# A change to a kernel

A Trainium2 kernel in raw Bass. Each change is traced through the code before it is run; then its result is given, and at the end why.

## The inputs

From the reference program:

~~~python
kernel_name = 'mk_adaln_ffn_d1_seqx_r4_d3d012'
_drawn_inputs = setup_inputs
def setup_inputs(seed: int=0):
    np.random.seed(seed)
    _w = jnp.asarray
    def _rec_inputs():
        import jax
        import jax.numpy as jnp
        _rk = jax.random.key(seed)
        x = -1.394e-06 + 0.9999 * jax.random.normal(jax.random.fold_in(_rk, 1), (4, 512, 512), jnp.float32)
        _lenS = 512 - jax.random.randint(jax.random.fold_in(_rk, 7), (4,), 0, max(1, 512 // 4) + 1, jnp.int32)
        _lenS2 = 512 - jax.random.randint(jax.random.fold_in(_rk, 8), (4,), 0, max(1, 512 // 4) + 1, jnp.int32)
        cond_2048 = -0.00499425 + 1.0058 * jax.random.normal(jax.random.fold_in(_rk, 11), (4, 512), jnp.float32)
        return (x, cond_2048)
    x, cond_2048 = _rec_inputs()
    def _L0_cond_setup():
        import jax, jax.numpy as jnp
        import numpy as np
        B, T, D = (16, 128, 512)
        key = jax.random.key(seed)
        k0, k1, k2, k3 = jax.random.split(key, 4)
        scale = 1.0 / np.sqrt(D)
        return {'initial_state': jax.random.normal(k0, (B, D), jnp.float32), 'inputs': jax.random.normal(k1, (B, T, D), jnp.float32), 'W_ih': jax.random.normal(k2, (D, 3 * D), jnp.float32) * scale, 'W_hh': jax.random.normal(k3, (D, 3 * D), jnp.float32) * scale, 'b_ih': jnp.zeros((3 * D,), jnp.float32), 'b_hh': jnp.zeros((3 * D,), jnp.float32)}
    _L0_cond_all = _L0_cond_setup()
    _L0_cond_in = {k: v for k, v in _L0_cond_all.items() if k in ('W_ih', 'W_hh', 'b_ih', 'b_hh')}
    del _L0_cond_all
    def _L0_ffn_setup():
        import jax, jax.numpy as jnp
        import numpy as np
        B, T, D, E, H = (4, 512, 512, 4, 2048)
        TOPK = 2
        CAPACITY_FACTOR = 1
        key = jax.random.key(seed)
        k0, k1, k2, k3 = jax.random.split(key, 4)
        x = jax.random.normal(k0, (B, T, D), dtype=jnp.float32)
        Wg = jax.random.normal(k1, (D, E), dtype=jnp.float32) * 0.02
        bg = jnp.zeros((E,), dtype=jnp.float32)
        W1 = jax.random.normal(k2, (E, D, H), dtype=jnp.float32) * (1.0 / np.sqrt(D))
        W2 = jax.random.normal(k3, (E, H, D), dtype=jnp.float32) * (1.0 / np.sqrt(H))
        return {'x': x, 'Wg': Wg, 'bg': bg, 'W1': W1, 'W2': W2}
    _L0_ffn_all = _L0_ffn_setup()
    _L0_ffn_in = {k: v for k, v in _L0_ffn_all.items() if k in ('Wg', 'bg', 'W1', 'W2')}
    del _L0_ffn_all
    return {'x': x, 'cond_2048': cond_2048, 'L0_cond_W_ih': _L0_cond_in['W_ih'], 'L0_cond_W_hh': _L0_cond_in['W_hh'], 'L0_cond_b_ih': _L0_cond_in['b_ih'], 'L0_cond_b_hh': _L0_cond_in['b_hh'], 'L0_ffn_Wg': _L0_ffn_in['Wg'], 'L0_ffn_bg': _L0_ffn_in['bg'], 'L0_ffn_W1': _L0_ffn_in['W1'], 'L0_ffn_W2': _L0_ffn_in['W2']}
def setup_inputs(seed=0):
    import zlib
    import numpy as np
    out = dict(_drawn_inputs(seed))
    spreads = {'L0_cond_b_ih': (0.0, 0.1), 'L0_cond_b_hh': (0.0, 0.1), 'L0_ffn_bg': (0.0, 0.1)}
    factors = {'cond_2048': 3.948}
    for name, (base, spread) in spreads.items():
        noise = np.random.default_rng([zlib.crc32(name.encode()), seed]).standard_normal(out[name].shape)
        drawn = base * np.exp(spread * noise) if base else spread * noise
        out[name] = jnp.asarray(drawn.astype(out[name].dtype))
    for name, factor in factors.items():
        out[name] = (out[name] * factor).astype(out[name].dtype)
    return out
~~~

## The kernel

This version passes the check below. Parts that the changes do not touch are left out, as marked.

~~~python
from contextlib import ExitStack
import numpy as np
import concourse.bass as bass
from concourse import mybir
ALU = mybir.AluOpType
ACT = mybir.ActivationFunctionType
AX = mybir.AxisListType
RMAX = bass.bass_isa.ReduceOp.max
F32 = mybir.dt.float32
F16 = mybir.dt.float16
BF16 = mybir.dt.bfloat16
I32 = mybir.dt.int32
P = 128
SEG = 16
BURN = 8
ROUGH = 20
FILLED = 24
# ... lines 18 to 24 stand in the diff
    NB, T, D = x.shape
    N = NB * T
    E, _, H = w1.shape
    CAP = N // E
    L = T // SEG
    COLS = NB * SEG
    KD = D // P
    KH = H // P
    NT = N // P
    NG = CAP // P
    ROW = D + E
    GCOLS = 512
# ... lines 37 to 42 stand in the diff
            return ctx.enter_context(nc.sbuf_tensor(name, shape, dt))
        def sem(name):
            return ctx.enter_context(nc.semaphore(name))
        ps = ctx.enter_context(nc.psum_tensor("ps", [P, 8, 512], F32))
# ... lines 47 to 50 left out
        gi = big[:, :].rearrange("p (n j g c) -> p n j g c", n=NC_, j=KD, g=3)
        CHUNK_GI = 3 * KD * GCOLS
        gi_rz = big[:, :].bitcast(F16).rearrange("p (n j q) -> p n j q", n=NC_, j=KD)[:, :, :, 0:4 * GCOLS].rearrange(
# ... lines 54 to 71 left out
        CHUNKS, CHUNK = 4, WM // 4
        whh_parts = wa[:, 0:KD * 3 * D].bitcast(F16).rearrange("p (k i m) -> p k i m", k=KD, i=2)
# ... lines 74 to 89 left out
        rz = gru_tmp(2 * KD * COLS).rearrange("p (j g c) -> p j g c", j=KD, g=2)
        rn = gru_tmp(KD * COLS).rearrange("p (j c) -> p j c", j=KD)
# ... lines 92 to 97 stand in the diff
        ocand_s = ocand[:, :, :].rearrange("p j (b s) -> p j b s", s=SEG)
        halves = sb("halves", [P, 2, KD, 2, COLS], F16)
        halves_s = halves[:, :, :, :, :].rearrange("p d k i (b s) -> p d k i b s", s=SEG)
        diag = sb("diag", [P, 2, P], BF16)
# ... lines 102 to 108 left out
        before = sb("before", [P, P], BF16)
# ... lines 110 to 112 left out
        bhh = sb("bhh", [P, 12])
        bsum = sb("bsum", [P, 12])
# ... lines 115 to 128 stand in the diff
        un_y = sb("un_y", [P, 1])
        un_gates = sb("un_gates", [P, 1])
        gates_scale = sb("gates_scale", [P, 1])
        bhn_s = sb("bhn_s", [P, KD])
        neg_scale = sb("neg_scale", [P, 1])
# ... lines 134 to 154 left out
        idx_out = sb("idx_out", [P, NG], I32)
        p_out = sb("p_out", [P, NG])
# ... lines 157 to 165 stand in the diff
            gathered tok_turned tokT_ready ffn1_mm hid_ready ffn2_mm y_ready scattered latched w_peak w_peak_all w_scaled w_high w_low prep hid_made hid_high y_scaled tok_high
            tables sp_waited pool_waited dve_waited pe_waited act_waited pool_consts""".split()
        S = {name: sem(name) for name in names}
# ... lines 169 to 171 left out
        S["x_loaded"] = [sem(f"x_loaded_{n}") for n in range(NC_)]
# ... lines 173 to 175 left out
        w_src = {W1: w1.rearrange("e (c p) h -> e p c h", p=P),
                 W2: w2.rearrange("e (c k p) d -> e p c k d", p=P, c=CHUNKS)}
        rows_dst = hs_rows.rearrange("(c n v) d -> v c n d", v=2, c=COLS)
        ROWS_B = 4
        HIGH, LOW = 0, 1
# ... lines 181 to 206 stand in the diff
            return KD * (i - ROUGH)
        MADE_ROUND, STEPS_ROUND = KD * (L + 1), KD * L
        FIRST = BURN + L
        MADE_F, LOWS_F, STEPS_F = made(FIRST), lows(FIRST), KD * FIRST
        @block.sync
        def _(sp):
            sp.dma_start(x_first, x_t[:, CHUNK_ORDER[0], :, :]).then_inc(S["x_loaded"][0], 16)
# ... lines 214 to 216 left out
            sp.dma_start(xT[:, 1, :, :], x_t[:, CHUNK_ORDER[1], :, :]).then_inc(S["x_loaded"][1], 16)
# ... lines 218 to 224 left out
            def load(which, e, fetched):
                for c in range(CHUNKS):
# ... lines 227 to 230 left out
                    src = w_src[which][bass.ds(e, 1), :, c]
                    if which == W1:
                        src = src.rearrange("o p h -> (o p) h")
                    else:
                        src = src.rearrange("o p k d -> (o p) k d")
# ... lines 236 to 245 left out
            with sp.Fori(1, E) as e:
                load(W1, e, 2 * e)
                load(W2, e, 2 * e + 1)
            sp.wait_ge(S["out_init"], 16)
            sp.wait_ge(S["rows_stored"], 32 * (NT // ROWS_B))
            sp.wait_ge(S["scattered"], 16 * NG * E)
# ... lines 252 to 261 stand in the diff
                if m % 4 == 0:
                    pe.wait_ge(S["wih_loaded"][m // 4], 16)
                for k in range(KD):
                    mm = pe.matmul(ps[:, 4 + m % 4, :], wih_sb[:, k, m * P:(m + 1) * P], x_first[:, k, :],
                                   start=(k == 0), stop=(k == KD - 1))
                mm.then_inc(S["gi_mm"], 1)
            def fill(first, last):
                for n in range(first, last):
                    q = n // GI_MMS
                    tile, left = 12 + n // (KD * 3), n % (KD * 3)
                    k, product = divmod(left, 3)
                    w, t = PRODUCTS[product]
                    m = TILES[tile][1]
                    if left == 0:
                        if n % GI_MMS == 0:
                            pe.wait_ge(S["wih_split"], KD)
                            pe.wait_ge(S["x_split"], KD * (q + 1))
                        bank_free(tile)
                    mm = pe.matmul(ps[:, 4 + tile % 4, :], wih_parts[:, w, k, m * P:(m + 1) * P],
# ... lines 281 to 342 stand in the diff
                gates_rough(i % 2, i)
            pe.wait_ge(S["whh_ready"], WHH_PIECES)
            for i in range(ROUGH, FIRST + L):
                if i < FILLED:
                    fill(FILL_STEP * i, FILL_STEP * i + FILL_STEP)
                if i == ROUGH:
                    pe.wait_ge(S["gi_low"], 8 * 3)
# ... lines 350 to 357 stand in the diff
                        for u in range(2):
                            done = KD * STEPS_C * c + 4 * u
                            gates(u, c, bass.ds(2 * COLS * i + u * COLS, COLS), base + 8 * i + done,
                                  low_base + 8 * i + done, steps + 8 * i + done)
            def any_apart(count):
                pe.wait_ge(S["worst_ready"], count)
                pe.matmul(ps[0:1, 4, 0:1], worst[:, 2:3], ones[:, 0:1], start=True, stop=True).then_inc(S["worst_mm"], 1)
            any_apart(1)
            pe.wait_ge(S["flag_ready"], 1)
            pe.sem_inc(S["pe_waited"], 1)
# ... lines 368 to 381 left out
            for n in range(NT):
# ... lines 383 to 385 left out
                for k in range(KD):
                    mm = pe.matmul(turn_ps[:, n % 4, k // 2, k % 2, :], states_of(n, k), turn[:, k, :], start=True, stop=True)
                mm.then_inc(S["turned"], 1)
            with pe.Fori(0, SEARCH_PASSES) as i:
                pe.wait_ge(S["above_ready"], i + 1)
                for n in range(NT):
                    mm = pe.matmul(ps[:, 6, 0:E * NCAND], onesb[:, :], above[:, n, :, :].rearrange("p e c -> p (e c)"),
# ... lines 393 to 425 left out
            def expert(e, last):
# ... lines 427 to 439 left out
                for g in range(NG):
                    if g >= 2:
                        pe.wait_ge(S["y_ready"], NG * e + g - 1)
                    for k in range(KH):
                        if g == 0:
                            pe.wait_ge(S["hid_ready"], KH * e + k + 1)
                        for n, (w, h) in enumerate(PRODUCTS):
                            mm = pe.matmul(ps[:, 2 + g % 2, :], hid[:, h, k, g * P:(g + 1) * P], w2p[:, w, k, :],
# ... lines 448 to 457 left out
        def _(act):
# ... lines 459 to 464 left out
            act.activation(worst[:, 3:4], ones[:, 0:1], ACT.Sigmoid).then_inc(S["tables"], 1)
            act.wait_ge(S["tables"], 1)
            act.wait_ge(S["bias_ready"], 1)
            def wih_high(k):
                act.activation(wih_parts[:, HIGH, k, :], wih_sb[:, k, :], ACT.Copy,
                               scale=scale[:, WIH:WIH + 1]).then_inc(S["wih_high"], 1)
            def whh_high(k):
                act.activation(whh_parts[:, k, HIGH, :], whh_sb[:, k, :], ACT.Copy,
                               scale=scale[:, WHH:WHH + 1]).then_inc(S["whh_high"], 1)
            def x_high(q, k):
# ... lines 475 to 500 stand in the diff
            wih_high(0)
            wih_high(1)
            first_tile(4)
            wih_high(2)
# ... lines 505 to 509 left out
            act.wait_ge(S["gates_known"], 1)
            whh_high(0)
            first_tile(7)
            whh_high(1)
            whh_high(2)
            first_tile(8)
# ... lines 516 to 548 stand in the diff
                    continue
                for t in range(12 + 3 * i // 2, 12 + 3 * (i + 1) // 2):
# ... lines 551 to 558 left out
            act.sem_inc(S["act_waited"], 1)
# ... lines 560 to 606 left out
        def _(pool):
# ... lines 608 to 619 left out
            pool.affine_select(out=columns[0:COLS], in_=columns[0:COLS], compare_op=ALU.is_ge, fill=1.0, base=0,
                               pattern=[[0, 2], [-1, COLS]], channel_multiplier=1).then_inc(S["consts_pool"], 1)
# ... lines 622 to 631 left out
            pool.memset(earlier[:, :, :], 0.0).then_inc(S["pool_consts"], 1)
            pool.wait_ge(S["pool_consts"], 6)
# ... lines 634 to 640 stand in the diff
            pool.partition_all_reduce(peak_all[:, X1:X1 + 1], peak[:, X1:X1 + 1], P, RMAX).then_inc(S["peak_known"], 1)
            pool.wait_ge(S["consts_dve"], 1)
# ... lines 643 to 649 stand in the diff
                def low_part(j):
                    pool.wait_ge(S["state_done"], base + (j + 1 - KD * (ROUGH - 1)))
# ... lines 652 to 662 stand in the diff
                    return lambda j: halves[:, i % 2, j, HIGH, :]
                if i < FIRST:
# ... lines 665 to 675 left out
            pool.sem_inc(S["pool_waited"], 1)
# ... lines 677 to 721 left out
        def _(dve):
# ... lines 723 to 727 left out
            dve.memset(halves[:, 0, :, :, :], 0.0).then_inc(S["high_ready"], KD)
            dve.sem_inc(S["rn_done"], KD)
# ... lines 730 to 734 left out
            dve.wait_ge(S["steps_made"], 1)
            dve.wait_ge(S["small_loaded"], 16 * 5)
# ... lines 737 to 742 stand in the diff
                ins.then_inc(S["chain"], 1)
                dve.wait_ge(S["chain"], link_n[0])
            def pow2(cols):
# ... lines 746 to 753 left out
            dve.tensor_reduce(chunk_peak[:, 3:4], x_first, AX.XY, ALU.max, apply_absolute_value=True
                              ).then_inc(S["chain"], 1)
            for g in range(3):
                dve.wait_ge(S["wih_loaded"][g], 16)
                dve.tensor_reduce(chunk_peak[:, g:g + 1], wih_sb[:, :, g * D:(g + 1) * D], AX.XY, ALU.max,
                                  apply_absolute_value=True).then_inc(S["chain"], 1)
# ... lines 760 to 765 left out
            link(dve.tensor_reduce(peak[:, X0:X0 + 1], xT[:, 1, :, :], AX.XY, ALU.max, apply_absolute_value=True))
            dve.tensor_tensor(peak[:, X0:X0 + 1], peak[:, X0:X0 + 1], chunk_peak[:, 3:4], ALU.max)
            link(dve.tensor_reduce(peak[:, WIH:WIH + 1], chunk_peak[:, 0:3], AX.X, ALU.max))
# ... lines 769 to 785 stand in the diff
                dve.wait_ge(S["wih_high"], k + 1)
                dve.scalar_tensor_tensor(wih_parts[:, LOW, k, :], wih_sb[:, k, :], scale[:, WIH:WIH + 1],
                                         wih_parts[:, HIGH, k, :], ALU.mult, ALU.subtract).then_inc(S["wih_split"], 1)
            def x_low(qk):
# ... lines 790 to 796 stand in the diff
                ins = dve.tensor_reduce(chunk_peak[:, k:k + 1], whh_sb[:, k, :], AX.X, ALU.max, apply_absolute_value=True)
                if k < KD - 1:
# ... lines 799 to 804 left out
            dve.sem_inc(S["peak_ready"], 1)
            wih_low(KD - 1)
            rz_low(6)
            dve.wait_ge(S["peak_known"], 2)
# ... lines 809 to 814 left out
            dve.sem_inc(S["gates_known"], 1)
# ... lines 816 to 818 left out
            for n in range(2, NC_):
                dve.wait_ge(S["x_loaded"][n], 16)
            link(dve.tensor_reduce(peak[:, X1:X1 + 1], hx[:, 2 * KD * GCOLS:KD * N], AX.X, ALU.max,
# ... lines 822 to 828 stand in the diff
            for q in range(2):
                ins = dve.tensor_scalar(diag[:, q, :], ident[:, :], un_gi[:, q:q + 1], 1.0 / GI_TO, ALU.mult, ALU.mult)
            link(ins)
            dve.sem_inc(S["diag_ready"], 1)
            dve.sem_inc(S["gi_known"], 1)
            def whh_low(n):
                k, g = divmod(n, 3)
                cols = slice(g * D, (g + 1) * D)
                dve.wait_ge(S["whh_high"], k + 1)
                dve.scalar_tensor_tensor(whh_parts[:, k, LOW, cols], whh_sb[:, k, cols], scale[:, WHH:WHH + 1],
                                         whh_parts[:, k, HIGH, cols], ALU.mult, ALU.subtract).then_inc(S["whh_ready"], 1)
            def step(gi_n, after, src, base, low, moved=False, between=()):
                dst = 1 - src
                if moved:
                    old = lambda a, j: a[:, j, :, 0:SEG - 1]
                    ocand_, zh_ = ocand_s, zh_s
                    high_of = lambda j: halves_s[:, dst, j, HIGH, :, 1:SEG]
                else:
                    old = lambda a, j: a[:, j, :]
# ... lines 848 to 854 stand in the diff
                    dve.wait_ge(S["rn_done"], base + (KD + j + 1))
# ... lines 856 to 871 stand in the diff
                                               scale[:, STATE:STATE + 1], None, ALU.mult))
                    link(dve.tensor_scalar(halves_s[:, dst, :, HIGH, :, 0:1], h0[:, :, :].unsqueeze(3),
                                           scale[:, STATE:STATE + 1], None, ALU.mult))
# ... lines 875 to 889 stand in the diff
                for n, (f, j) in enumerate(exact if low else rough):
                    f(j)
# ... lines 892 to 898 stand in the diff
                    ins = dve.tensor_copy(starts(k), ends(k))
                ins.then_inc(S["start_saved"], 1)
                dve.wait_ge(S["start_saved"], 3 * count + 1)
                dve.tensor_copy(halves[:, 0, :, HIGH, :], starts_all).then_inc(S["start_saved"], 1)
                dve.wait_ge(S["start_saved"], 3 * count + 2)
                dve.sem_inc(S["high_ready"], KD)
                dve.tensor_tensor(halves[:, 0, :, LOW, :], starts_all, halves[:, 0, :, HIGH, :],
                                  ALU.subtract).then_inc(S["start_saved"], 1)
                dve.wait_ge(S["start_saved"], 3 * count + 3)
                dve.sem_inc(S["low_ready"], KD)
                dve.sem_inc(S["last_low_ready"], KD)
# ... lines 910 to 912 left out
            for i in range(FIRST + L):
                q, s = divmod(i, STEPS_C)
# ... lines 915 to 921 stand in the diff
                    after = lambda j, i=i: carried[:, (i + 1) % 2, j, :]
                else:
                    after = lambda j, i=i: hs[:, j, i - FIRST + 1, :]
# ... lines 925 to 935 stand in the diff
                    with dve.Fori(0, STEPS_C // 2) as i:
                        for u in range(2):
                            slot = STEPS_C * c + 2 * i + (u + 1)
                            step(lambda j, u=u: gi[:, bass.ds(c, 1), j, 2, bass.ds(2 * COLS * i + u * COLS, COLS)
                                                   ].rearrange("p o c -> p (o c)"),
                                 lambda j, slot=slot: hs[:, j, bass.ds(slot, 1), :].rearrange(
                                     "p k o c -> p (k o) c" if isinstance(j, slice) else "p o c -> p (o c)"),
                                 u, steps + KD * STEPS_C * c + 8 * i + 4 * u, True)
            def check(count):
                dve.wait_ge(S["low_ready"], count * MADE_ROUND + (LOWS_F + MADE_ROUND))
                dve.wait_ge(S["state_done"], count * STEPS_ROUND + (STEPS_F + STEPS_ROUND - KD * (ROUGH - 1)))
                for k in range(KD):
                    dve.tensor_tensor(gap_s[:, k, :, 0:SEG - 1], hs_s[:, k, L, :, 0:SEG - 1], hs_s[:, k, 0, :, 1:SEG],
                                      ALU.subtract)
                dve.tensor_reduce(worst[:, 1:2], hs[:, :, L, :], AX.XY, ALU.max, apply_absolute_value=True
                                  ).then_inc(S["check_a"], 2)
                dve.wait_ge(S["check_a"], 4 * count + 2)
                dve.tensor_reduce(worst[:, 0:1], gap_s[:, :, :, 0:SEG - 1], AX.XYZ, ALU.max, apply_absolute_value=True
                                  ).then_inc(S["check_a"], 1)
                dve.wait_ge(S["check_a"], 4 * count + 3)
                dve.scalar_tensor_tensor(worst[:, 2:3], worst[:, 1:2], TOL, worst[:, 0:1],
                                         ALU.mult, ALU.is_lt).then_inc(S["worst_ready"], 1)
                next_start(count)
                dve.wait_ge(S["worst_mm"], count + 1)
                dve.tensor_copy(flag[0:1, bass.ds(count, 1)], ps[0:1, 4, 0:1]).then_inc(S["check_a"], 1)
                dve.wait_ge(S["check_a"], 4 * count + 4)
# ... lines 962 to 978 left out
            def chunk_max(which, c, order):
                dve.wait_ge(S["stage_loaded"][c], 16 * order + 16)
                dve.tensor_reduce(chunk_peak[:, c:c + 1], stage[:, c * CHUNK:(c + 1) * CHUNK], AX.X, ALU.max,
                                  apply_absolute_value=True).then_inc(S["chunk_peaks"], 1)
# ... lines 983 to 1072 left out
                dve.tensor_reduce(thr[:, :], keep[:, :, :], AX.X, ALU.max).then_inc(S["chain"], 1)
# ... lines 1074 to 1159 left out
    kd, steps = d // P, t // SEG
# ... lines 1161 to 1174 left out
def kernel(**inputs):
# ... lines 1176 to 1179 left out
    for name, a in laid_out(inputs).items():
        a = np.ascontiguousarray(a)
        arrays[f"in_{name}"] = a
        args.append(nc.dram_tensor(f"in_{name}", a.shape, mybir.dt.from_np(a.dtype), kind="ExternalInput").ap())
# ... lines 1184 to 1190 left out
~~~

## The check

Each version is built for the chip and then run in the instruction-level simulator with its race detector on. The run must end, and the outputs must be finite and agree with the reference within bounds. A version can fail by a data race, a semaphore race, a deadlock, NaN or inf, wrong values, a read of memory that it has not written, or a refusal by the build. The simulator fills memory that was never written with NaN and refuses most reads of bytes that still belong to an earlier tile. The race detector takes semaphore waits and drains, with what follows from them, as order. Queue order serves between TensorE's matmuls and transposes, except in the row-tile case below; on another engine it does not order a compute instruction's write after an earlier compute instruction's read, whatever the distance. It also counts as data races, when nothing orders them, two engines on one PSUM bank and 32-partition quadrant, reads included; two matmuls from different row tiles of one tiling mode into one bank and quadrant; and two Pool instructions in which different Q7 cores both read or both write the same 16 partitions, the cores being counted from each operand's start partition. A wait on an engine's compute instruction covers its earlier compute instructions. Most reads of SBUF or PSUM bytes last written under another tensor's name are refused, padding included.

## Change 1, to the kernel above

~~~diff
--- before.py
+++ after.py
@@ -18,7 +18,7 @@
 TOL = float(2.0 ** -20)
 SCALE_TO = 10
 HIDDEN_TO = float(2.0 ** -16)
-WHH, STATE, W1, W2, WIH, X0, X1 = range(7)
+WHH, STATE, W1, W2, WIH, X0, BIAS, X1 = range(8)
 SEARCH_BITS = 3
 SEARCH_PASSES = 10
 def gru_moe(nc, x, x_t, cond_t, w_ih, w_hh, b_ih, b_hh, wg, bg, w1, w2, hs_rows, out):
@@ -37,6 +37,7 @@
     NC_ = N // GCOLS
     STEPS_C = GCOLS // COLS
     NCAND = 2 ** SEARCH_BITS
+    GI_RING = 3
     assert 2 * COLS == P and KD == 4 and NC_ == 4 and STEPS_C == BURN == 8 and NG == 4 and E == 4
     with ExitStack() as ctx:
         def sb(name, shape, dt=F32):
@@ -92,6 +93,7 @@
         cand_in = gru_tmp(KD * COLS).rearrange("p (j c) -> p j c", j=KD)
         cand = gru_tmp(KD * COLS).rearrange("p (j c) -> p j c", j=KD)
         zh = gru_tmp(KD * COLS).rearrange("p (j c) -> p j c", j=KD)
+        wz = sb("wz", [P, KD, COLS])
         zh_s = zh[:, :, :].rearrange("p j (b s) -> p j b s", s=SEG)
         assert gone[0] <= KD * H
         ocand = sb("ocand", [P, KD, COLS])
@@ -115,14 +117,17 @@
         h0 = sb("h0", [P, KD, NB])
         wg_sb = sb("wg_sb", [P, KD, E])
         bg_sb = sb("bg_sb", [P, E])
-        peak = sb("peak", [P, 7])
-        peak_all = sb("peak_all", [P, 7])
-        scale = sb("scale", [P, 7])
-        unscale = sb("unscale", [P, 7])
+        peak = sb("peak", [P, 8])
+        peak_all = sb("peak_all", [P, 8])
+        scale = sb("scale", [P, 8])
+        unscale = sb("unscale", [P, 8])
         un_gi = sb("un_gi", [P, 2])
-        first_scale = sb("first_scale", [P, 1])
+        gi_scale = sb("gi_scale", [P, 2])
+        bias_gi = sb("bias_gi", [P, 2, 8])
+        gi_full = sb("gi_full", [P, GI_RING, GCOLS])
         bsum_g = sb("bsum_g", [P, 12])
         warm = sb("warm", [P, 1])
+        bias_room = sb("bias_room", [P, 1])
         chunk_peak = sb("chunk_peak", [P, 4])
         hid_scale = sb("hid_scale", [P, 1])
         un_hid_in = sb("un_hid_in", [P, 1])
@@ -157,9 +162,8 @@
         turn = sb("turn", [P, KD, P + E])
         turn_ps = ps[:, :, 0:2 * (P + E)].rearrange("p (n b) (k c) -> p n b k c", b=2, k=2)
         gate_ps = ps[:, 0:4, 0:3 * COLS].rearrange("p j (g c) -> p j g c", g=3)
-        update_ps = ps[:, 4:8, 0:COLS]
         names = """small_loaded out_init consts_pool consts_dve bias_ready
-             gi_mm gi_high gi_low gi_n_done diag_ready r_done z_done gates_known gi_known x_known wih_high wih_split whh_high x_high x_split peak_ready peak_known chain whh_ready zh_done warmed high_ready state_done low_ready last_low_ready gates_mm rn_done
+             gi_mm gi_high gi_low gi_kept diag_ready sig_done wz_done gates_known gi_known x_known wih_high wih_split whh_high x_high x_split peak_ready peak_known chain whh_ready zh_done warmed high_ready state_done low_ready last_low_ready gates_mm rn_done
             candin_ready tanh_done ocand_done start_saved check_a worst_ready worst_mm flag_ready
             gru_over turned probs_in rows_copied rows_stored steps_made exp_in exp_done
             above_ready turn_ready shares_added chunk_peaks total_mm masks_ready eq_mm sel_ready pos_mm pos_ready slots_ready list_mm idx_ready
@@ -181,26 +185,29 @@
         W2_SPLIT_AT = (4, 6, 8, 10)
         PRODUCTS = ((HIGH, HIGH), (HIGH, LOW), (LOW, HIGH))
         INJECT = 2
-        ORDER = ((INJECT, 0, 0), (INJECT, 1, 0), (HIGH, 0, 0), (INJECT, 2, 0), (HIGH, 1, 0), (HIGH, 2, 0),
-                 (HIGH, 2, 1), (HIGH, 1, 1), (INJECT, 3, 0), (HIGH, 0, 1), (HIGH, 3, 0), (HIGH, 3, 1),
-                 (LOW, 0, 0), (HIGH, 1, 2), (HIGH, 0, 2), (LOW, 0, 1), (HIGH, 0, 3), (LOW, 0, 2),
-                 (LOW, 1, 1), (LOW, 0, 3), (HIGH, 1, 3), (LOW, 1, 0), (LOW, 1, 3), (LOW, 1, 2),
-                 (HIGH, 2, 2), (HIGH, 2, 3), (LOW, 2, 3), (LOW, 2, 1), (LOW, 2, 2), (LOW, 2, 0),
-                 (HIGH, 3, 2), (LOW, 3, 1), (HIGH, 3, 3), (LOW, 3, 2), (LOW, 3, 3), (LOW, 3, 0))
+        ORDER = ((INJECT, 0, 0), (INJECT, 1, 0), (INJECT, 2, 0), (HIGH, 1, 0), (HIGH, 2, 0), (HIGH, 0, 0),
+                 (LOW, 0, 0), (HIGH, 1, 1), (LOW, 1, 0), (HIGH, 2, 1), (INJECT, 3, 0), (HIGH, 0, 1),
+                 (HIGH, 1, 2), (LOW, 1, 1), (LOW, 2, 1), (HIGH, 0, 2), (LOW, 0, 1), (HIGH, 0, 3),
+                 (LOW, 0, 2), (LOW, 0, 3), (HIGH, 1, 3), (LOW, 1, 3), (LOW, 1, 2), (LOW, 2, 0),
+                 (HIGH, 2, 3), (LOW, 2, 2), (LOW, 2, 3), (HIGH, 2, 2), (LOW, 3, 0), (LOW, 3, 3),
+                 (HIGH, 3, 3), (LOW, 3, 1), (HIGH, 3, 0), (LOW, 3, 2), (HIGH, 3, 1), (HIGH, 3, 2))
         FILLS = (13, 2, 2, 1)
         FILL_STEP = sum(FILLS)
         GI_MMS = 12 * KD * 3
         assert FILL_STEP * STEPS_C == GI_MMS
         CHUNK_ORDER = (3, 0, 1, 2)
         WHH_PIECES = 3 * KD
-        INJECT_AT = 12
+        WHH_AT = {5: (0, 1), 6: (2, 3), 7: (4, 5), 8: (6, 7), 13: (8, 9), 14: (10,), 15: (11,)}
         GI_TO = float(2.0 ** -16)
+        BIAS_TO = float(2.0 ** -8)
+        LOW_BY = "DDDD"
+        POOL_LOWS = LOW_BY.count("P")
         TILES = tuple((CHUNK_ORDER[0], m) for m in range(12)) + tuple(
             (c, 4 * g + j) for c in CHUNK_ORDER[1:] for j in range(KD) for g in range(3))
         def rz_count(t):
             return sum(m < 8 for _, m in TILES[:t])
-        def n_count(t):
-            return t - rz_count(t)
+        def x_scale(q):
+            return scale[:, X1:X1 + 1] if q else scale[:, X0:X0 + 1]
         def made(i):
             return KD * i
         def lows(i):
@@ -252,10 +259,8 @@
         @block.tensor
         def _(pe):
             def bank_free(t):
-                if t >= 4 and TILES[t - 4][1] < 8:
-                    pe.wait_ge(S["gi_low"], rz_count(t - 3))
-                elif t >= 4:
-                    pe.wait_ge(S["gi_n_done"], n_count(t - 3))
+                if t >= 4:
+                    pe.wait_ge(S["gi_kept"], t - 3)
             pe.wait_ge(S["x_loaded"][0], 16)
             for m in range(12):
                 bank_free(m)
@@ -281,62 +286,49 @@
                                    x_parts[:, q, t, k, :], start=(left == 0), stop=(left == KD * 3 - 1))
                     if left == KD * 3 - 1:
                         mm.then_inc(S["gi_mm"], 1)
-            def gate_of(j, g, apart):
-                return update_ps[:, j, :] if g == 1 and apart else gate_ps[:, j, g, :]
-            def unit(h, j, k, src, products, stop, apart):
+            def unit(h, j, k, src, products, stop):
                 for w in products:
                     for g in range(3):
-                        mm = pe.matmul(gate_of(j, g, apart), whh_parts[:, k, w, (4 * g + j) * P:(4 * g + j + 1) * P],
+                        mm = pe.matmul(gate_ps[:, j, g, :], whh_parts[:, k, w, (4 * g + j) * P:(4 * g + j + 1) * P],
                                        halves[:, src, k, h, :], start=False,
                                        stop=(stop and w == products[-1]), skip_group_check=True)
                 if stop:
                     mm.then_inc(S["gates_mm"], 1)
-            def inject(j, c, cols, parts, steps, apart):
+            def inject(j, c, cols, parts, steps):
                 pe.wait_ge(S["rn_done"], steps + j + 1)
-                pe.wait_ge(S["z_done"], steps + j + 1)
-                scaled = diag[:, 1 if c in (1, 2) else 0, :]
                 for part in parts:
-                    if apart:
-                        for g in range(2):
-                            pe.matmul(gate_of(j, g, True), scaled, gi_rz[:, c, j, part, g, cols],
-                                      start=(part == HIGH), stop=False, skip_group_check=True)
-                    else:
-                        pe.matmul(gate_ps[:, j, 0:2, :], scaled, gi_rz[:, c, j, part, :, cols],
-                                  start=(part == HIGH), stop=False, skip_group_check=True)
+                    pe.matmul(gate_ps[:, j, 0:2, :], diag[:, 1 if c in (1, 2) else 0, :], gi_rz[:, c, j, part, :, cols],
+                              start=(part == HIGH), stop=False, skip_group_check=True)
             def place(i):
                 return (i // STEPS_C + CHUNK_ORDER[0]) % NC_, slice(i % STEPS_C * COLS, (i % STEPS_C + 1) * COLS)
             def gates_rough(src, i):
                 n = FILL_STEP * i
                 for k in range(KD):
-                    if k == 0:
-                        fill(n, n + INJECT_AT)
-                        if i % STEPS_C == 0:
-                            pe.wait_ge(S["gi_high"], 8 * (i // STEPS_C) + 8)
-                        for j in range(KD):
-                            inject(j, *place(i), (HIGH,), KD * i, False)
-                        fill(n + INJECT_AT, n + FILLS[0])
-                    else:
-                        fill(n + sum(FILLS[:k]), n + sum(FILLS[:k + 1]))
+                    fill(n + sum(FILLS[:k]), n + sum(FILLS[:k + 1]))
+                    if k == 0 and i % STEPS_C == 0:
+                        pe.wait_ge(S["gi_high"], 8 * (i // STEPS_C) + 8)
                     pe.wait_ge(S["high_ready"], made(i) + k + 1)
                     for j in range(KD):
-                        unit(HIGH, j, k, src, (HIGH,), k == KD - 1, False)
-            def gates(src, c, cols, base, low_base, steps, apart=True):
+                        if k == 0:
+                            inject(j, *place(i), (HIGH,), KD * i)
+                        unit(HIGH, j, k, src, (HIGH,), k == KD - 1)
+            def gates(src, c, cols, base, low_base, steps):
                 seen = set()
                 done = dict.fromkeys(range(KD), 0)
                 for h, j, k in ORDER:
                     if h == INJECT:
-                        inject(j, c, cols, (HIGH, LOW), steps, apart)
+                        inject(j, c, cols, (HIGH, LOW), steps)
                         continue
                     if (h, k) not in seen:
                         seen.add((h, k))
                         if h == HIGH:
                             pe.wait_ge(S["high_ready"], base + k + 1)
-                        elif k < KD - 1:
-                            pe.wait_ge(S["low_ready"], low_base + k + 1)
                         else:
-                            pe.wait_ge(S["last_low_ready"], low_base + KD)
+                            by = LOW_BY[k]
+                            pe.wait_ge(S["low_ready" if by == "P" else "last_low_ready"],
+                                       low_base + LOW_BY[:k].count(by) + 1)
                     done[j] += 1
-                    unit(h, j, k, src, (HIGH, LOW) if h == HIGH else (HIGH,), done[j] == 2 * KD, apart)
+                    unit(h, j, k, src, (HIGH, LOW) if h == HIGH else (HIGH,), done[j] == 2 * KD)
             pe.wait_ge(S["diag_ready"], 1)
             pe.wait_ge(S["whh_high"], KD)
             for i in range(ROUGH):
@@ -350,8 +342,7 @@
                 if i == FILLED:
                     pe.wait_ge(S["gi_high"], 8 * NC_)
                     pe.wait_ge(S["gi_low"], 8 * NC_)
-                    pe.wait_ge(S["gi_n_done"], KD * NC_)
-                gates(i % 2, *place(i), made(i), lows(i), KD * i, i >= FILLED)
+                gates(i % 2, *place(i), made(i), lows(i), KD * i)
             def run(base, low_base, steps):
                 for c in range(NC_):
                     with pe.Fori(0, STEPS_C // 2) as i:
@@ -475,26 +466,30 @@
                 if q > 0 and k == 0:
                     act.wait_ge(S["x_split"], KD * q)
                 act.activation(x_parts[:, q, HIGH, k, :], xT[:, q + 1, k, :], ACT.Copy,
-                               scale=scale[:, X0 + min(q, 1):X0 + min(q, 1) + 1]).then_inc(S["x_high"], 1)
-            def first_tile(m):
-                act.wait_ge(S["gi_mm"], m + 1)
-                if m < 8:
-                    act.activation(gi_rz[:, CHUNK_ORDER[0], m % 4, HIGH, m // 4, :], ps[:, 4 + m % 4, :], ACT.Copy,
-                                   scale=first_scale[:, 0:1]).then_inc(S["gi_high"], 1)
-                else:
-                    act.activation(gi[:, CHUNK_ORDER[0], m % 4, 2, :], ps[:, 4 + m % 4, :], ACT.Identity,
-                                   bias=bsum_g[:, m:m + 1], scale=gates_scale[:, 0:1]).then_inc(S["gi_n_done"], 1)
-            def tile(t):
+                               scale=x_scale(q)).then_inc(S["x_high"], 1)
+            def keep_tile(t, q, sc, g_sc):
                 c, m = TILES[t]
                 act.wait_ge(S["gi_mm"], t + 1)
                 if m < 8:
-                    act.activation(gi_rz[:, c, m % 4, HIGH, m // 4, :], ps[:, 4 + t % 4, :], ACT.Copy, scale=GI_TO
-                                   ).then_inc(S["gi_high"], 1)
+                    if rz_count(t) >= GI_RING:
+                        act.wait_ge(S["gi_low"], rz_count(t) - GI_RING + 1)
+                    act.activation(gi_full[:, rz_count(t) % GI_RING, :], ps[:, 4 + t % 4, :], ACT.Identity,
+                                   bias=bias_gi[:, q, m:m + 1], scale=sc).then_inc(S["gi_kept"], 1)
                 else:
                     act.activation(gi[:, c, m % 4, 2, :], ps[:, 4 + t % 4, :], ACT.Identity, bias=bsum_g[:, m:m + 1],
-                                   scale=un_gi[:, 1 if c in (1, 2) else 0:2 if c in (1, 2) else 1]
-                                   ).then_inc(S["gi_n_done"], 1)
-            act.sem_inc(S["z_done"], KD)
+                                   scale=g_sc).then_inc(S["gi_kept"], 1)
+            def first_tile(m):
+                keep_tile(m, 0, gi_scale[:, 0:1], gates_scale[:, 0:1])
+                if m < 8:
+                    act.wait_ge(S["gi_kept"], m + 1)
+                    rz_high(m)
+            def rz_high(t):
+                c, m = TILES[t]
+                act.activation(gi_rz[:, c, m % 4, HIGH, m // 4, :], gi_full[:, rz_count(t) % GI_RING, :], ACT.Copy
+                               ).then_inc(S["gi_high"], 1)
+            def tile(t):
+                q = 1 if TILES[t][0] in (1, 2) else 0
+                keep_tile(t, q, GI_TO, un_gi[:, q:q + 1])
             act.wait_ge(S["x_known"], 1)
             for m in range(4):
                 first_tile(m)
@@ -516,33 +511,25 @@
             whh_high(3)
             for m in range(9, 12):
                 first_tile(m)
-            def step(base, apart=True):
-                def reset_gate(j):
+            def step(base):
+                def sig(j):
                     act.wait_ge(S["gates_mm"], base + j + 1)
-                    act.activation(rz[:, j, 0, :], gate_ps[:, j, 0, :], ACT.Sigmoid, bias=bsum[:, j:j + 1],
-                                   scale=un_gates[:, 0:1]).then_inc(S["r_done"], 1)
-                def update_gate(j):
-                    if apart:
-                        act.wait_ge(S["gates_mm"], base + j + 1)
-                    else:
-                        act.wait_ge(S["rn_done"], base + (KD + j + 1))
-                    act.activation(rz[:, j, 1, :], update_ps[:, j, :] if apart else gate_ps[:, j, 1, :], ACT.Sigmoid, bias=bsum[:, KD + j:KD + j + 1],
-                                   scale=un_gates[:, 0:1]).then_inc(S["z_done"], 1)
+                    act.activation(rz[:, j, :, :], gate_ps[:, j, 0:2, :], ACT.Sigmoid,
+                                   scale=un_gates[:, 0:1]).then_inc(S["sig_done"], 1)
+                def kept_of(j):
+                    act.wait_ge(S["sig_done"], base + j + 1)
+                    act.activation(wz[:, j, :], rz[:, j, 1, :], ACT.Identity, bias=scale[:, STATE:STATE + 1],
+                                   scale=neg_scale[:, 0:1]).then_inc(S["wz_done"], 1)
                 def tanh(j):
                     act.wait_ge(S["candin_ready"], base + j + 1)
                     act.activation(cand[:, j, :], cand_in[:, j, :], ACT.Tanh,
                                    scale=un_gates[:, 0:1]).then_inc(S["tanh_done"], 1)
-                alone = ((reset_gate, 0), (update_gate, 0), (reset_gate, 1), (update_gate, 1), (tanh, 0),
-                         (reset_gate, 2), (tanh, 1), (update_gate, 2), (reset_gate, 3), (tanh, 2),
-                         (update_gate, 3), (tanh, 3))
-                shared = ((reset_gate, 0), (reset_gate, 1), (update_gate, 0), (tanh, 0), (reset_gate, 2),
-                          (update_gate, 1), (tanh, 1), (reset_gate, 3), (update_gate, 2), (tanh, 2),
-                          (update_gate, 3), (tanh, 3))
-                for f, j in (alone if apart else shared):
+                for f, j in ((sig, 0), (sig, 1), (kept_of, 0), (sig, 2), (tanh, 0), (kept_of, 1), (tanh, 1), (sig, 3),
+                             (kept_of, 2), (tanh, 2), (kept_of, 3), (tanh, 3)):
                     f(j)
             act.wait_ge(S["gi_known"], 1)
             for i in range(FIRST + L):
-                step(KD * i, i >= FILLED)
+                step(KD * i)
                 if i == 2 * STEPS_C:
                     act.wait_ge(S["whh_ready"], WHH_PIECES)
                 if i >= FILLED:
@@ -634,7 +621,7 @@
             pool.affine_select(out=earlier[:, :, :], in_=earlier[:, :, :], compare_op=ALU.is_ge, fill=1.0, base=0,
                                pattern=[[-1, E], [1, E]], channel_multiplier=0).then_inc(S["consts_pool"], 1)
             pool.wait_ge(S["peak_ready"], 1)
-            pool.partition_all_reduce(peak_all[:, WIH:X0 + 1], peak[:, WIH:X0 + 1], P, RMAX).then_inc(S["peak_known"], 1)
+            pool.partition_all_reduce(peak_all[:, WIH:BIAS + 1], peak[:, WIH:BIAS + 1], P, RMAX).then_inc(S["peak_known"], 1)
             pool.wait_ge(S["peak_ready"], 2)
             pool.partition_all_reduce(peak_all[:, 0:2], peak[:, 0:2], P, RMAX).then_inc(S["peak_known"], 1)
             pool.wait_ge(S["peak_ready"], 3)
@@ -643,7 +630,7 @@
             pool.tensor_tensor(warm[:, :], ones[:, 0:1], ones[:, 0:1], ALU.mult).then_inc(S["warmed"], 1)
             def step(before, after, dst, base, low):
                 def carry(j):
-                    pool.wait_ge(S["z_done"], base + (KD + j + 1))
+                    pool.wait_ge(S["sig_done"], base + (j + 1))
                     if not isinstance(base, int):
                         pool.sem_inc(S["pool_waited"], 1)
                     pool.tensor_tensor(zh[:, j, :], rz[:, j, 1, :], before(j), ALU.mult).then_inc(S["zh_done"], 1)
@@ -652,11 +639,11 @@
                     if not isinstance(base, int):
                         pool.sem_inc(S["pool_waited"], 1)
                     pool.tensor_tensor(halves[:, dst, j, LOW, :], after(j), halves[:, dst, j, HIGH, :], ALU.subtract
-                                       ).then_inc(S["low_ready"], 2 if j == KD - 2 else 1)
+                                       ).then_inc(S["low_ready"], 1 + (KD - POOL_LOWS if j == POOL_LOWS - 1 else 0))
                 for j in range(KD):
                     carry(j)
                 if low:
-                    for j in range(KD - 1):
+                    for j in range(POOL_LOWS):
                         low_part(j)
             def held(i):
                 if i < ROUGH:
@@ -737,6 +724,7 @@
             dve.tensor_tensor(bsum[:, 0:8], bih[:, 0:8], bhh[:, 0:8], ALU.add)
             dve.tensor_copy(bsum[:, 8:12], bih[:, 8:12]).then_inc(S["bias_ready"], 1)
             dve.wait_ge(S["bias_ready"], 1)
+            dve.tensor_reduce(peak[:, BIAS:BIAS + 1], bsum[:, 0:8], AX.X, ALU.max, apply_absolute_value=True)
             link_n = [0]
             def link(ins):
                 link_n[0] += 1
@@ -769,17 +757,29 @@
             dve.sem_inc(S["peak_ready"], 1)
             dve.tensor_reduce(peak[:, STATE:STATE + 1], h0[:, :, :], AX.XY, ALU.max, apply_absolute_value=True)
             dve.wait_ge(S["peak_known"], 1)
+            link(dve.tensor_scalar(peak_all[:, WIH:WIH + 1], peak_all[:, WIH:WIH + 1], 1e-30, None, ALU.max))
+            link(dve.reciprocal(bias_room[:, :], peak_all[:, WIH:WIH + 1]))
+            link(dve.scalar_tensor_tensor(bias_room[:, :], peak_all[:, BIAS:BIAS + 1], BIAS_TO, bias_room[:, :],
+                                          ALU.mult, ALU.mult))
+            link(dve.tensor_tensor(peak_all[:, X0:X0 + 1], peak_all[:, X0:X0 + 1], bias_room[:, :], ALU.max))
             pow2(slice(WIH, X0 + 1))
-            link(dve.scalar_tensor_tensor(first_scale[:, :], scale[:, WIH:WIH + 1], GI_TO, scale[:, X0:X0 + 1],
-                                          ALU.mult, ALU.mult))
+            def gi_scales(q):
+                link(dve.scalar_tensor_tensor(gi_scale[:, q:q + 1], scale[:, WIH:WIH + 1], GI_TO,
+                                              scale[:, X0 if q == 0 else X1:(X0 if q == 0 else X1) + 1],
+                                              ALU.mult, ALU.mult))
+                link(dve.tensor_scalar(bias_gi[:, q, :], bsum[:, 0:8], gi_scale[:, q:q + 1], None, ALU.mult))
+            gi_scales(0)
             dve.sem_inc(S["x_known"], 1)
+            def rz_high(t):
+                c, m = TILES[t]
+                dve.wait_ge(S["gi_kept"], t + 1)
+                dve.tensor_copy(gi_rz[:, c, m % 4, HIGH, m // 4, :], gi_full[:, rz_count(t) % GI_RING, :]
+                                ).then_inc(S["gi_high"], 1)
             def rz_low(t):
                 c, m = TILES[t]
                 dve.wait_ge(S["gi_high"], rz_count(t + 1))
-                dve.scalar_tensor_tensor(gi_rz[:, c, m % 4, LOW, m // 4, :], ps[:, 4 + t % 4, :],
-                                         first_scale[:, 0:1] if t < 12 else GI_TO,
-                                         gi_rz[:, c, m % 4, HIGH, m // 4, :], ALU.mult, ALU.subtract
-                                         ).then_inc(S["gi_low"], 1)
+                dve.tensor_tensor(gi_rz[:, c, m % 4, LOW, m // 4, :], gi_full[:, rz_count(t) % GI_RING, :],
+                                  gi_rz[:, c, m % 4, HIGH, m // 4, :], ALU.subtract).then_inc(S["gi_low"], 1)
             for m in range(4):
                 rz_low(m)
             def wih_low(k):
@@ -790,7 +790,7 @@
                 q, k = qk
                 dve.wait_ge(S["x_high"], KD * q + k + 1)
                 dve.scalar_tensor_tensor(x_parts[:, q, LOW, k, :], xT[:, q + 1, k, :],
-                                         scale[:, X0 + min(q, 1):X0 + min(q, 1) + 1],
+                                         x_scale(q),
                                          x_parts[:, q, HIGH, k, :], ALU.mult, ALU.subtract).then_inc(S["x_split"], 1)
             for k in range(KD):
                 dve.wait_ge(S["whh_loaded"][k], 16)
@@ -822,7 +822,9 @@
                                    apply_absolute_value=True))
             dve.sem_inc(S["peak_ready"], 1)
             dve.wait_ge(S["peak_known"], 3)
+            link(dve.tensor_tensor(peak_all[:, X1:X1 + 1], peak_all[:, X1:X1 + 1], bias_room[:, :], ALU.max))
             pow2(slice(X1, X1 + 1))
+            gi_scales(1)
             dve.tensor_tensor(un_gi[:, 0:1], unscale[:, WIH:WIH + 1], unscale[:, X0:X0 + 1], ALU.mult)
             link(dve.tensor_tensor(un_gi[:, 1:2], unscale[:, WIH:WIH + 1], unscale[:, X1:X1 + 1], ALU.mult))
             link(dve.tensor_scalar(un_gi[:, :], un_gi[:, :], gates_scale[:, 0:1], None, ALU.mult))
@@ -848,7 +850,7 @@
                     ocand_, zh_ = ocand, zh
                     high_of = lambda j: halves[:, dst, j, HIGH, :]
                 def reset(j):
-                    dve.wait_ge(S["r_done"], base + j + 1)
+                    dve.wait_ge(S["sig_done"], base + j + 1)
                     dve.scalar_tensor_tensor(rn[:, j, :], gate_ps[:, j, 2, :], bhn_s[:, j:j + 1], rz[:, j, 0, :],
                                              ALU.add, ALU.mult).then_inc(S["rn_done"], 1)
                 def candidate_in(j):
@@ -856,16 +858,14 @@
                     dve.tensor_tensor(cand_in[:, j, :], rn[:, j, :], gi_n(j), ALU.add).then_inc(S["candin_ready"], 1)
                 def one_less_z(j):
                     dve.wait_ge(S["tanh_done"], base + j + 1)
-                    dve.scalar_tensor_tensor(ocand[:, j, :], rz[:, j, 1, :], -1.0, cand[:, j, :],
-                                             ALU.add, ALU.mult).then_inc(S["ocand_done"], 1)
+                    dve.wait_ge(S["wz_done"], base + j + 1)
+                    dve.tensor_tensor(ocand[:, j, :], wz[:, j, :], cand[:, j, :], ALU.mult).then_inc(S["ocand_done"], 1)
                 def blend(j):
                     dve.wait_ge(S["zh_done"], base + j + 1)
                     dve.wait_ge(S["ocand_done"], base + j + 1)
-                    dve.scalar_tensor_tensor(high_of(j), old(ocand_, j), neg_scale[:, 0:1], old(zh_, j),
-                                             ALU.mult, ALU.add).then_inc(S["high_ready"], 1)
+                    dve.tensor_tensor(high_of(j), old(ocand_, j), old(zh_, j), ALU.add).then_inc(S["high_ready"], 1)
                 def keep_state(j):
-                    dve.scalar_tensor_tensor(after(j), old(ocand_, j), neg_scale[:, 0:1], old(zh_, j),
-                                             ALU.mult, ALU.add).then_inc(S["state_done"], 1)
+                    dve.tensor_tensor(after(j), old(ocand_, j), old(zh_, j), ALU.add).then_inc(S["state_done"], 1)
                 def first_column(after_too):
                     if after_too:
                         link(dve.tensor_scalar(hs_s[:, :, 0, :, 0:1], h0[:, :, :].unsqueeze(3),
@@ -875,15 +875,16 @@
                 def other_work(j):
                     for f, n in between:
                         f(n)
-                def last_low(j):
+                def low_part(j):
                     dve.wait_ge(S["state_done"], base + (j + 1 - KD * (ROUGH - 1)))
                     whole = hs[:, j, 0, :] if moved else after(j)
                     dve.tensor_tensor(halves[:, dst, j, LOW, :], whole, halves[:, dst, j, HIGH, :], ALU.subtract
-                                      ).then_inc(S["last_low_ready"], KD)
-                exact = ((reset, 0), (candidate_in, 0), (reset, 1), (candidate_in, 1), (one_less_z, 0), (blend, 0),
-                         (reset, 2), (one_less_z, 1), (candidate_in, 2), (blend, 1), (reset, 3), (candidate_in, 3),
-                         (keep_state, 0), (keep_state, 1), (one_less_z, 2), (one_less_z, 3), (blend, 2), (keep_state, 2),
-                         (blend, 3), (keep_state, 3))
+                                      ).then_inc(S["last_low_ready"], 1 + (POOL_LOWS if j == KD - 1 else 0))
+                exact = ((reset, 0), (candidate_in, 0), (reset, 1), (candidate_in, 1), (reset, 2),
+                         (one_less_z, 0), (candidate_in, 2), (blend, 0), (keep_state, 0), (one_less_z, 1),
+                         (low_part, 0), (blend, 1), (reset, 3), (candidate_in, 3), (one_less_z, 2),
+                         (keep_state, 1), (blend, 2), (low_part, 1), (one_less_z, 3), (keep_state, 2), (blend, 3),
+                         (keep_state, 3), (low_part, 2), (low_part, 3))
                 rough = ((reset, 0), (candidate_in, 0), (reset, 1), (candidate_in, 1), (one_less_z, 0), (reset, 2),
                          (blend, 0), (candidate_in, 2), (one_less_z, 1), (reset, 3), (blend, 1), (candidate_in, 3),
                          (one_less_z, 2), (blend, 2), (one_less_z, 3), (blend, 3), (other_work, 0))
@@ -892,7 +893,6 @@
                     if moved and n == 0:
                         first_column(low)
                 if low:
-                    last_low(KD - 1)
                     other_work(0)
             def shift(count, ends, starts, starts_all):
                 for k in range(KD):
@@ -915,7 +915,7 @@
                 c, cols = (q + CHUNK_ORDER[0]) % NC_, slice(s * COLS, (s + 1) * COLS)
                 moved = i in (BURN - 1, FIRST - 1)
                 if s == 0 and i <= FILLED:
-                    dve.wait_ge(S["gi_n_done"], KD * (q + 1))
+                    dve.wait_ge(S["gi_kept"], 12 * (q + 1))
                 if moved and i == FIRST - 1:
                     after = lambda j: hs_s[:, j, 0, :, 1:SEG]
                 elif i < FIRST:
@@ -925,11 +925,13 @@
                 between = []
                 if 0 < i < FILLED:
                     until = 3 * (i + 1) if i == FILLED - 1 else 3 * i
-                    between += [(rz_low, t) for t in range(12 + 3 * (i - 1) // 2, 12 + until // 2) if TILES[t][1] < 8]
-                if s < KD and q < 2:
-                    between.append((x_low, (q + 1, s)))
-                if KD <= i < KD + WHH_PIECES:
-                    between.append((whh_low, i - KD))
+                    for t in range(12 + 3 * (i - 1) // 2, 12 + until // 2):
+                        if TILES[t][1] < 8:
+                            between += [(rz_high, t), (rz_low, t)]
+                if 1 <= s <= KD and q < 2:
+                    between.append((x_low, (q + 1, s - 1)))
+                for n in WHH_AT.get(i, ()):
+                    between.append((whh_low, n))
                 step(lambda j, c=c, cols=cols: gi[:, c, j, 2, cols], after, i % 2, KD * i, i >= ROUGH - 1, moved, between)
             def run(steps):
                 with dve.Fori(0, NC_) as c:
~~~

### Trace

1. The hunks in order.
   - Constants: a BIAS column, `GI_RING = 3`, and new tensors `wz`, `gi_scale`, `bias_gi`, `gi_full`, `bias_room`. `update_ps` goes.
   - Semaphores: `gi_n_done`, `r_done` and `z_done` give way to `gi_kept`, `sig_done` and `wz_done`.
   - `ORDER` is new, as are `WHH_AT`, `LOW_BY = "DDDD"` and `POOL_LOWS`.
   - PE: `bank_free` waits `gi_kept`. All gates stay in banks 0-3. Injects move, and LOW waits are chosen by `LOW_BY`.
   - ACT: `keep_tile` writes `gi_full`, `rz_high` runs for the first tiles, and `sig`/`kept_of` are new.
   - Pool: the reduce covers BIAS, `carry` waits `sig_done`, and `low_part` loops over `range(POOL_LOWS)`.
   - DVE: bias room, `gi_scales`, `rz_high`/`rz_low` from `gi_full`, plain adds for state, four `low_part` calls, and a new `between` list.

2. Does `ORDER` keep every product? It has 36 entries: 4 injects, 16 HIGH and 16 LOW. Each j gets k = 0..3 in both kinds. The first entry for j=3 after its inject is (LOW,3,0). The groups end at (LOW,0,3), (LOW,1,2), (HIGH,2,2) and (HIGH,3,2), that is j = 0,1,2,3, so `gates_mm` counts in j order. Each inject's `start` clears the bank before that j's units. This is sound.

3. Do readers and writers of gate banks 0-3 collide? `sig(j)` reads r and z after `gates_mm`. `reset(j)` reads n after `sig_done` of the same j. The next inject waits `rn_done` at `steps + j + 1`. With the initial 4, step i-1 gives 4 + 4(i-1) + j + 1 = 4i + j + 1. All three engines are in a chain on the bank.

4. Is `gi_full` reused too early? Tile t goes to slot `rz_count(t) % 3`, and ACT waits `gi_low >= rz_count(t) - 2`. Tile 3 waits 1, so `rz_low(0)` has finished with slot 0. Tile 7 waits 5, while DVE reaches `rz_low(6)` before it increments `gates_known`. ACT passes `gates_known` before tile 7. The places of `rz_low(4)` and `rz_low(5)` are in left-out lines. PE's `bank_free(t)` waits `gi_kept >= t - 3`, which is tile t-4 copied out. The bank reuse is covered.

5. Is the new blend right? `wz = -scale*z + scale`, times `cand`, plus `zh`: this is (1-z)·scale·cand + z·h. `kept_of` follows `sig_done`, and `one_less_z` waits `wz_done`. The previous step's readers of `wz` and `zh` on DVE precede `high_ready` (and in exact steps `last_low_ready`), which PE awaits before the next gates. The values and the reuse hold.

6. `WHH_AT` holds 2+2+2+2+2+1+1 = 12 pieces, the last at i=15. ACT waits `whh_ready` at i=16. `x_low` now runs at s = 1..4. PE's fill at i=8 needs `x_split` 8, which DVE reaches at i=4. These counts agree.

7. Who now raises `gi_high` for later tiles, and when? ACT's `first_tile` raises it 8 times. ACT's `tile(t)` now calls only `keep_tile`, which increments `gi_kept`. From tile 12 on, the increment comes from DVE's `rz_high(t)`, inside `between`, which `rough` runs last through `(other_work, 0)`.
   - DVE at step i covers `range(12 + 3 * (i - 1) // 2, 12 + until // 2)` with `until = 3 * i`.
   - Step 1: 12..12, so tile 12.
   - Step 2: 13..14, so tile 13 (14 is an n tile).
   - Step 7: start 12 + 18//2 = 21, end 12 + 21//2 = 22, so tile 21.
   - Step 8: start 12 + 21//2 = 22, end 24, so tile 22 (23 is an n tile).
   - After step 7 the rz tiles done are 12, 13, 15, 16, 18, 19 and 21, seven in all. `gi_high` is 8 + 7 = 15.

8. What does PE need at step 8? `gates_rough` has `if k == 0 and i % STEPS_C == 0: pe.wait_ge(S["gi_high"], 8 * (i // STEPS_C) + 8)`. At i=8 this is 16, and it stands before every inject and unit of the step. Before the change ACT raised `gi_high` in its `tile(t)`, and ACT handles tiles 22 and 23 at the end of its step 7 (`range(12 + 3 * i // 2, 12 + 3 * (i + 1) // 2)` gives 22..23). So 16 was reached without DVE's step 8.

9. Can DVE reach `rz_high(22)` while PE stands there? DVE's step 8 first waits `gi_kept >= 24`, which ACT's step 7 meets. It then enters `step`, whose first item is `reset(0)`, waiting `sig_done >= 33`. ACT's `sig(0)` of step 8 waits `gates_mm >= 33`. That increment comes from PE's units of step 8, which come after the `gi_high` wait for 16. `rz_high(22)` comes after all of DVE's resets, blends and waits of the step. The cycle is PE → `gi_high` 16 → DVE `other_work` of step 8 → `sig_done` → ACT → `gates_mm` → PE. No timing avoids it.

10. Is `low_ready` fed? With `LOW_BY = "DDDD"`, `POOL_LOWS` is 0, so Pool's `for j in range(POOL_LOWS)` is empty. DVE's `low_part` raises only `last_low_ready`. Yet `check` still has `dve.wait_ge(S["low_ready"], count * MADE_ROUND + (LOWS_F + MADE_ROUND))`. With L=32 and FIRST=40, `LOWS_F` = 80 and `MADE_ROUND` = 132, so the first check needs 212. Formerly Pool gave 4 for each of steps 19..71: 53·4 = 212 exactly. Now none of these arrives. The printed `sem_inc(S["low_ready"], KD)` belongs to the routine for the next start, called in `check` after that wait. PE's `any_apart(1)` needs `worst_ready` from this same `check`. This is a second stop, later than step 8.

11. Weighing. The arithmetic, the gate banks and the ring hold. The cycle at step 8 is met first, is certain on every schedule and follows from printed lines alone. The unfed `low_ready` would stop the run later in any case. Neither needs a race or wrong data beforehand. The forecast is a run that never ends, with PE waiting for `gi_high` 16 at 15.

Verdict before the run: it deadlocks (chance of passing: 2 in 100).

### Result

The version deadlocked.

~~~text
DeadlockException: Deadlock detected!
simulate(): machine quiescent with 33 timeline(s) still parked — deadlock:
  core 0 I-14087: parked on SemWait { wait: SyncWait { sync_type: semaphore, id: 130, ant_name: Some("gates_mm"), wait_mode: sem_ge_imm, wait_value: Some(33), wait_reg: None }, receive_overhead_ns: 8 }
  core 0 I-16200: parked on SemWait { wait: SyncWait { sync_type: semaphore, id: 110, ant_name: Some("sig_done"), wait_mode: sem_ge_imm, wait_value: Some(33), wait_reg: None }, receive_overhead_ns: 35 }
[cut]
~~~

## Trying a fix

Steps 7 to 9 found this fault: the parked wait for `gates_mm` 33 is ACT's in step 8, and `sig_done` 33 is what Pool's `carry(0)` and DVE's `reset(0)` of step 8 wait for; the rest is cut. A repair must supply `gi_high` 16 and 24 beforehand. Step 10's unfed `low_ready` needs mending too.

~~~diff
--- before.py
+++ after.py
@@ -925,6 +925,7 @@
                 between = []
                 if 0 < i < FILLED:
-                    until = 3 * (i + 1) if i == FILLED - 1 else 3 * i
-                    for t in range(12 + 3 * (i - 1) // 2, 12 + until // 2):
+                    since = 3 * i if s == 0 else 3 * (i - 1)
+                    until = 3 * (i + 1) if s == STEPS_C - 1 else 3 * i
+                    for t in range(12 + since // 2, 12 + until // 2):
                         if TILES[t][1] < 8:
                             between += [(rz_high, t), (rz_low, t)]
@@ -945,5 +946,5 @@
                                  u, steps + KD * STEPS_C * c + 8 * i + 4 * u, True)
             def check(count):
-                dve.wait_ge(S["low_ready"], count * MADE_ROUND + (LOWS_F + MADE_ROUND))
+                dve.wait_ge(S["last_low_ready"], count * MADE_ROUND + (LOWS_F + MADE_ROUND))
                 dve.wait_ge(S["state_done"], count * STEPS_ROUND + (STEPS_F + STEPS_ROUND - KD * (ROUGH - 1)))
                 for k in range(KD):
~~~

DVE splits tiles 22 and 34 at the end of steps 7 and 15, after its blends, and skips them in steps 8 and 16. ACT's copy of tile 22 needs only `gi_low` 13, so no new cycle arises. `check` now counts `last_low_ready`: 53 steps of 4 give 212, and each round adds 128 plus 4. The risk is a left-out wait on `low_ready`, or a race or value error after step 8; neither shows in the printed lines. Chance of passing: 82 in 100.

The patched version passed the check.

The patched version passed; it was not run on a chip. The pass confirms both hunks together: tiles 22 and 34 are split before PE needs them, and `check` gets its 212. It cures the fault and gives up nothing of the change. The `low_ready` hunk was not tested alone. Should `LOW_BY` ever hold a "P", `check` would also have to wait for `low_ready`, since `last_low_ready` does not cover Pool's reads.

## Why change 1 failed

The deciding rule comes from the code: an in-order stream cannot pass a wait whose increment depends on its own later work. Before the change ACT raised `gi_high` for tile 22 after its own step 7, and Pool's `low_part` fed the count that `check` awaited. A chip would hang as well, since these are real semaphore waits.

The trace in hindsight. The forecast was right: steps 7 to 9 decided it, and they hold.

Step 10's second stop was not run in the failing version, because step 8 comes first. Its arithmetic holds, and the patched version removes that stop by waiting for `last_low_ready`, which counts the same per step and per round. The wait it replaces covered Pool's reads in `low_part`, and with `POOL_LOWS` 0 there are none.

Step 4 left the places of `rz_low(4)` and `rz_low(5)` to unprinted lines; the result shows that the run got past those tiles.

To carry over. When a semaphore's increments move to another engine's end-of-step work, recount its value at each step where a consumer waits for a whole chunk, and check that the last increment does not need that consumer's own step. When a producer loop becomes empty, look for every remaining wait on its semaphore.
